# A change to a kernel

A Trainium2 kernel in Tile. Each change is traced through the code before it is run; then its result is given, and at the end why.

## The inputs

From the reference program:

~~~python
kernel_name = 'mk_flamingo_gated_d4_seqx_r4_ef3dc3'
~~~

The reference program's inputs, by name, type and shape:

~~~text
x: float32 [8, 256, 256]
ctx_1024: float32 [8, 256, 256]
mask_1x1xSxS2_bk1: bool [1, 1, 256, 256]
mask_BxS2_bf0: bool [8, 256]
g_xattn: float32 [4]
g_ffn: float32 [4]
L0_xattn_Wq: float32 [256, 256]
L0_xattn_Wk: float32 [256, 256]
L0_xattn_Wv: float32 [256, 256]
L0_xattn_Wo: float32 [256, 256]
L0_ffn_Wr: float32 [256, 8]
L0_ffn_br: float32 [8]
L0_ffn_W_up: float32 [4, 256, 682]
L0_ffn_b_up: float32 [4, 682]
L0_ffn_W_down: float32 [8, 682, 256]
L0_ffn_b_down: float32 [8, 256]
L1_xattn_Wq_w: float32 [256, 256]
L1_xattn_Wq_b: float32 [256]
L1_xattn_Wk_w: float32 [256, 256]
L1_xattn_Wk_b: float32 [256]
L1_xattn_Wv_w: float32 [256, 256]
L1_xattn_Wv_b: float32 [256]
L1_xattn_Wo_w: float32 [256, 256]
L1_xattn_Wo_b: float32 [256]
L1_ffn_rhs: float32 [256, 256]
L2_xattn_wq: float32 [256, 256]
L2_xattn_bq: float32 [256]
L2_xattn_wk: float32 [256, 256]
L2_xattn_bk: float32 [256]
L2_xattn_wv: float32 [256, 256]
L2_xattn_bv: float32 [256]
L2_xattn_wo: float32 [256, 256]
L2_xattn_bo: float32 [256]
L2_ffn_w1_w: float32 [1024, 256]
L2_ffn_w1_s: float32 [1024]
L2_ffn_w2_w: float32 [1024, 256]
L2_ffn_w2_s: float32 [1024]
L2_ffn_h1_w: float32 [1024, 1024]
L2_ffn_h1_s: float32 [1024]
L2_ffn_h2_w: float32 [1024, 1024]
L2_ffn_h2_s: float32 [1024]
L2_ffn_w3_w: float32 [256, 1024]
L2_ffn_w3_s: float32 [256]
L3_xattn_Wq: float32 [256, 256]
L3_xattn_bq: float32 [256]
L3_xattn_Wkv: float32 [256, 512]
L3_xattn_bkv: float32 [512]
L3_xattn_Wo: float32 [256, 256]
L3_xattn_bo: float32 [256]
L3_ffn_router_w: float32 [8, 256]
L3_ffn_w1: float32 [8, 256, 1024]
L3_ffn_w2: float32 [8, 1024, 256]
~~~

## The kernel

This version passes the check below. Parts that the changes do not touch are left out, as marked.

~~~python
import heapq
from contextlib import ExitStack
import numpy as np
import concourse.bass as bass
import concourse.tile as tile
from concourse import mybir
from concourse.masks import make_identity
from concourse._compat import with_exitstack
F32 = mybir.dt.float32
F32R = mybir.dt.float32r
BF16 = mybir.dt.bfloat16
I32 = mybir.dt.int32
# ... lines 13 to 17 left out
P = 128
B, S, D = 8, 256, 256
N = B * S
NT = N // P
H, DK = 16, 16
HP = 32
NG = 4
# ... lines 25 to 39 left out
class Plan:
    SWITCH = 1.3
    def __init__(self, hop, pe, **free):
        self.hop = hop
        self.pe = pe
        self.free, self.waiting = {k: list(range(n)) for k, n in free.items()}, {k: [] for k in free}
        self.queue, self.busy = {e: [] for e in "PDA"}, dict.fromkeys("PDA", 0.0)
        self.happened, self.hoping = set(), {}
        self.events, self.now, self.count, self.alive, self.table = [], 0.0, 0, 0, None
# ... lines 49 to 65 left out
    def obey(self, p, c):
        while c is not None:
# ... lines 68 to 77 left out
            if kind == "some":
                n = min(c[2], len(self.free[what]))
                if n == 0:
                    p[2] = None
                    self.waiting[what].append((p[0], self.count, p, lambda number: [number]))
                    return
                value = [self.free[what].pop(0) for _ in range(n)]
            elif kind == "get":
                if not self.free[what]:
                    p[2] = None
                    self.waiting[what].append((p[0], self.count, p, lambda number: number))
# ... lines 89 to 129 left out
    def run(self, gens):
# ... lines 131 to 135 left out
        assert self.alive == 0, (self.alive, {k: len(v) for k, v in self.waiting.items()}, self.hoping.keys())
@with_exitstack
def flamingo_kernel(ctx: ExitStack, tc: tile.TileContext, a: dict, out: bass.AP):
    nc = tc.nc
    const = ctx.enter_context(tc.tile_pool(name="const", bufs=1))
    xp = ctx.enter_context(tc.tile_pool(name="x", bufs=1))
# ... lines 142 to 150 left out
    def psum_m(name, k=None):
        nonlocal n_m
        if k is None:
            k, n_m = n_m % banks, n_m + 1
        return ps_m.tile([P, 512], F32, tag=f"m{k}", name=name)
    def psum_o(name):
        return psum_m(name) if ps_o is None else ps_o.tile([P, 512], F32, tag="o", name=name)
    def open_psum(stack, n, m, o):
# ... lines 159 to 162 left out
        ps_o = stack.enter_context(tc.tile_pool(name=f"ps_o{n}", bufs=o, space=PSUM)) if o else None
    def open_ffn(stack, l):
        nonlocal sm, rt, big
        sm = stack.enter_context(tc.tile_pool(name=f"ffn_small{l}", bufs=2))
        rt = stack.enter_context(tc.tile_pool(name=f"route{l}", bufs=1))
        big = stack.enter_context(tc.tile_pool(name=f"hidden{l}", bufs=2))
    x_t = []
    for i in range(NT):
        x_t.append(xp.tile([P, D], F32, tag=f"x{i}", name=f"x{i}"))
# ... lines 172 to 206 left out
    cols = const.tile([P, P], I32, tag="cols", name="cols")
    nc.gpsimd.iota(cols, pattern=[[1, P]], base=P, channel_multiplier=-1)
# ... lines 209 to 229 left out
    def load_in(l, n, bias, pool, packed, queue=nc.sync):
# ... lines 231 to 253 left out
    def load_v(l, w, pool):
        w["wv"] = pool.tile([P, 2, D], F32, tag=f"wv{l}", name=f"wv{l}")
        nc.sync.dma_start(out=w["wv"], in_=a[f"wv{l}"].rearrange("(c p) n -> p c n", p=P))
        if l > 0:
            w["vb"] = pool.tile([1, D], F32, tag=f"vb{l}", name=f"vb{l}")
# ... lines 259 to 286 left out
    ctxT = []
# ... lines 288 to 308 left out
        for _ in range(3):
# ... lines 310 to 330 left out
        bank = yield "get", "m"
        yield "P", 0.6
        ps = psum_m(f"lnps{n}_{b}", bank).rearrange("p (c t n) -> p c t n", c=2, t=2)
# ... lines 334 to 338 left out
        bank, ps = yield from turn(n, b, xn, rows)
# ... lines 340 to 354 left out
        ps = ps.rearrange("p (t n) -> p t n", t=2)
# ... lines 356 to 362 left out
                nc.tensor.matmul(ps[:, t, :], ones_f[0:1, :], w["vb"], start=False, stop=True)
        return ps
    def step_x(l, b, w, oT, ng):
        bank = yield "get", "m"
        bias = w.get("ob")
# ... lines 368 to 386 left out
    class KeyLayer:
        def __init__(self, l, w, pool, places):
# ... lines 389 to 391 left out
            for k in range(places):
                if l == 0:
                    V = pool.tile([P, 2, H, HP], F32, tag=f"V{l}_{k}", name=f"V{l}_{k}", bufs=1)
# ... lines 395 to 399 left out
        def through(self, b):
            l, w = self.l, self.w
            place = yield "get", f"layer{l}"
            if l > 0:
                kv = act.tile([P, 2 * NG * S], F32, tag=f"kv{l}", name=f"kv{l}_{b}", bufs=1)
# ... lines 405 to 407 left out
            if l == 0:
                kT = act.tile([P, NG, S], F32, tag=f"kT{l}_{place}", name=f"kT{l}_{b}", bufs=1)
                V = self.V[place]
            else:
                kT = kv[:, 0 : NG * S].rearrange("p (g n) -> p g n", g=NG)
                V = kv[:, NG * S :].rearrange("p (t h d) -> p t h d", t=2, h=H)
            nm = self.nm[place]
            def project(i):
# ... lines 416 to 418 left out
                if l == 0:
                    for c in range(2):
                        nc.tensor.matmul(
                            ps[:, 1, :], w["wk"][:, c, i * P : (i + 1) * P], ctxT[b][:, c, :],
# ... lines 423 to 433 left out
                yield "A", 0.5 * len(groups), None
                for k, g in enumerate(groups):
                    nc.scalar.activation(qT[:, g, :], ps[:, k, :], AF.Identity, bias=w["qb"][:, g : g + 1])
                if l == 0:
                    yield "D", 0.45
                    nc.vector.tensor_scalar(kT[:, i, :], ps[:, 1, :], w["kb"][:, i : i + 1], None, ALU.add)
                yield "put", "m", bank
                yield "set", ("qk", l, b, i)
            def all_values():
                bank = yield "get", "m"
                yield "P", 1.85
                ps = values(l, b, w, psum_m(f"v{l}_{b}", bank))
                yield "D", 0.7
                nc.vector.tensor_copy(V[:, :, :, 0:DK], ps.rearrange("p t (h d) -> p t h d", d=DK))
# ... lines 448 to 451 left out
            for g in range(NG):
# ... lines 453 to 460 left out
                left, take = halves()
                while left:
# ... lines 463 to 485 left out
            for g in range(NG):
# ... lines 487 to 490 left out
                left, take = halves()
                while left:
# ... lines 493 to 510 left out
                yield "start", self.weigh(b, g, n_e, e, V, oT)
# ... lines 512 to 514 left out
            for j in range(4):
                nc.sync.dma_start(
                    out=dn[j * 32 : (j + 1) * 32, :],
                    in_=oT[j * HP + DK : j * HP + DK + 1].rearrange("o g n -> o (g n)").rearrange("o (k c) -> o k c", c=32),
                )
            yield "delay", 3.0
# ... lines 521 to 530 left out
            yield "delay", 2.5
            number = yield "get", "tree"
            R = act.tile([P, NG * S], F32, tag=f"tree{number}", name=f"R{l}_{b}", bufs=1)
            for j in range(4):
                nc.sync.dma_start(out=R[j * HP : (j + 1) * HP, :], in_=rd[j].partition_broadcast(HP))
            yield "delay", 3.0
# ... lines 537 to 550 left out
        def exponentials(self, b, g, k, ps, s, e):
            l = self.l
            yield "A", 1.05, "exp"
# ... lines 554 to 556 left out
        def shift(self, b, gp, qT, nm):
# ... lines 558 to 561 left out
            bank = yield "get", "m"
            yield "P", 0.55
            ps = psum_m(f"nmT{l}_{b}_{gp}", bank)
# ... lines 565 to 571 left out
        def weigh(self, b, g, n_e, e, V, oT):
# ... lines 573 to 575 left out
            bank = yield "get", "m"
            yield "P", 1.05
            po = psum_m(f"av{l}_{b}_{g}", bank)[:, 0:S]
            for kt in range(2):
                for j in range(4):
                    nc.tensor.matmul(
                        po[j * HP : (j + 1) * HP, :], V[:, kt, 4 * g + j, :], e[:, j // 2, j % 2, kt, :],
# ... lines 583 to 585 left out
            yield "A", 0.4, None
# ... lines 587 to 589 left out
    class PackedLayer:
        def __init__(self, l, w):
            self.l, self.w = l, w
        def through(self, b):
            l, w = self.l, self.w
            slot = yield "get", "slot"
            if l == 3:
                yield "await", ("kv3", b)
            kv = act.tile([P, 1280], F32, tag=f"kv_{slot}", name=f"kv{l}_{b}", bufs=1)
            nc.sync.dma_start(out=kv, in_=kvd[l][b])
            kT = kv[:, 0:512].rearrange("p (g n) -> p g n", g=2)
            V = kv[:, 512:].rearrange("p (t h k d) -> p t h k d", t=2, h=8, k=3)
            n_x, xb = yield from normed(2 * l, b)
            qT = act.tile([P, 2, 2, S], F32, tag=f"qT_{slot}", name=f"qT{l}_{b}", bufs=1)
            bank = yield "get", "m"
            yield "P", 1.85
            ps = psum_m(f"q{l}_{b}", bank).rearrange("p (g n) -> p g n", g=2)
# ... lines 607 to 612 left out
            yield "A", 2.2, None
            for g in range(2):
                for k in range(2):
                    nc.scalar.activation(
                        qT[:, g, k, :], ps[:, g, :], AF.Identity, bias=w["qb2"][:, g, k : k + 1], scale=half[:, k : k + 1]
# ... lines 618 to 620 left out
            yield from self.attend(b, qT, kT, V, oT)
            yield from step_x(l, b, w, oT, 2)
            yield "put", "slot", slot
    class HeadLayer(PackedLayer):
        def attend(self, b, qT, kT, V, oT):
            l = self.l
            e, n_e = {}, {}
            def scores(qh, kt):
# ... lines 629 to 631 left out
                left, take = halves()
                while left:
# ... lines 634 to 646 left out
            def copied(qh, kt, i, ps, s):
                yield "A", 1.05, None
# ... lines 649 to 652 left out
            def weights(qh, kt):
# ... lines 654 to 661 left out
                for k in range(2):
                    number = yield "get", "tree"
                    yield "D", 1.25
                    m = act.tile([P, 8, P], F32, tag=f"tree{number}", name=f"hm{l}_{b}_{qh}_{kt}_{k}", bufs=1)
                    if k == 0:
# ... lines 667 to 670 left out
                        yield "A", 1.95, "exp"
# ... lines 672 to 680 left out
            def weigh(qh):
                for kt in range(2):
                    yield "await", ("weights", l, b, qh, kt)
                bank = yield "get", "m"
                yield "P", 1.95
                po = psum_m(f"av{l}_{b}_{qh}", bank)[:, 0:S].rearrange("p (g n) -> p g n", g=2)
                for g in range(2):
                    for kt in range(2):
                        for k in range(2):
                            for j in range(4):
                                nc.tensor.matmul(
                                    po[j * HP : (j + 1) * HP, g, :],
                                    V[:, kt, 4 * g + j, k : k + 2, :].rearrange("p k d -> p (k d)"),
# ... lines 694 to 698 left out
                yield "A", 0.4, None
# ... lines 700 to 707 left out
    class QueryLayer(PackedLayer):
        def __init__(self, l, w, pool):
            super().__init__(l, w)
            self.vz = []
            for k in range(3):
                v = pool.tile([P, 4, 3, DK], F32, tag=f"vz{k}", name=f"vz{l}_{k}", bufs=1)
                nc.gpsimd.memset(v[:, :, 1, :], 0.0)
                self.vz.append(v)
        def attend(self, b, qT, kT, V, oT):
            l = self.l
            def weigh(n, g, kt, n_e, e, m, z):
                for i in range(2):
                    yield "await", ("exponentials", n, i)
                n_v = yield "get", "vz"
# ... lines 722 to 724 left out
                nc.vector.tensor_tensor(
                    v[:, :, 0:3:2, :], V[:, kt, 4 * g : 4 * g + 4, 0:3:2, :],
                    z.unsqueeze(3).to_broadcast([P, 4, 2, DK]), ALU.mult,
                )
                bank = yield "get", "m"
                yield "P", 1.05
                po = psum_m(f"av{l}_{b}_{g}_{kt}", bank)[:, 0:S]
# ... lines 732 to 739 left out
                if kt == 0:
                    yield "A", 0.4, None
# ... lines 742 to 748 left out
            def exponentials(n, i, ps, s, m, z, e):
                yield "D", 1.25
                nc.vector.tensor_reduce(m[:, 2 * i : 2 * i + 2], ps, axis=AX.X, op=ALU.max, negate=True)
                yield "A", 2.85, "exp"
                for jj in range(2):
                    for k in range(2):
                        j = 2 * i + jj
                        nc.scalar.activation(
                            e[:, i, jj, k, :], ps[:, jj, k, :], AF.Exp,
                            bias=m[:, j, k : k + 1], accum_out=z[:, j, k : k + 1],
# ... lines 759 to 761 left out
            for g in range(2):
                for kt in range(2):
# ... lines 764 to 768 left out
                    left, take = halves()
                    while left:
# ... lines 771 to 784 left out
    def halves():
        left = [0, 1]
        def take():
            tiles = yield "some", "s", len(left)
            return [(left.pop(0), s) for s in tiles]
        return left, take
    def keys_and_values(l, b, w, kv):
        ng = NG if l == 2 else 2
        k = kv[:, 0 : ng * S].rearrange("p (g n) -> p g n", g=ng)
        if l == 2:
            mu = lp.tile([1, S], U8, tag="mrow_u8", name=f"mrow_u8{b}")
            nc.sync.dma_start(out=mu, in_=a["mask2"][b : b + 1, :])
            mrow = lp.tile([1, S], BF16, tag="mrow", name=f"mrow{b}")
            nc.gpsimd.tensor_scalar(mrow, mu, BIG, None, ALU.mult)
        for g0 in range(0, ng, 2):
            ps = psum_s(f"k{l}_{b}_{g0}")[:, 0]
            for i in range(2):
                g = g0 + i
                for c in range(2):
                    nc.tensor.matmul(
                        ps[:, i, :], w["wk"][:, c, g * P : (g + 1) * P], ctxT[b][:, c, :],
                        start=(c == 0), stop=(c == 1 and l != 2),
                    )
                if l == 2:
                    nc.tensor.matmul(ps[:, i, :], emask, mrow, start=False, stop=True)
                nc.scalar.activation(k[:, g, :], ps[:, i, :], AF.Identity, bias=w["kb"][:, g : g + 1])
            yield 1700
        ps = values(l, b, w, psum_s(f"v{l}_{b}")[:, 0].rearrange("p t n -> p (t n)"))
        if l == 2:
            nc.scalar.copy(
                kv[:, NG * S :].rearrange("p (t h d) -> p t h d", t=2, h=H)[:, :, :, 0:DK],
                ps.rearrange("p t (h d) -> p t h d", d=DK),
            )
        else:
            V = kv[:, 512:].rearrange("p (t h k d) -> p t h k d", t=2, h=8, k=3)
            for t in range(2):
# ... lines 821 to 826 stand in the diff
        kv = big.tile([P, 4, 2, S], F32, tag="h1", name="kvs3").rearrange("p k c n -> p (k c n)")[:, 0:1280]
        kb = w_pool.tile([P, 2], F32, tag="kb3", name="kb3")
        for g in range(NG):
            nc.sync.dma_start(
                out=kb[(g % 2) * 64 : (g % 2 + 1) * 64, g // 2 : g // 2 + 1],
                in_=a["kb3"][:, g : g + 1].rearrange("(j r) o -> j r o", r=HP)[:, :DK, :],
            )
        for c in range(2):
            nc.sync.dma_start(
                out=wt[:, 0, c, :].rearrange("p (h d) -> p h d", d=DK),
                in_=a["wk3"][c * P : (c + 1) * P, :].rearrange("p (h r) -> p h r", r=HP)[:, :, :DK],
# ... lines 838 to 840 left out
        nc.gpsimd.memset(kv[:, 512:].rearrange("p (t h k d) -> p t h k d", t=2, h=8, k=3)[:, :, :, 1, :], 0.0)
        for b in range(B):
            nc.sync.dma_start(
                out=ctx_t[b // 4][:, b % 4], in_=a["ctxT"][:, b * S : (b + 1) * S].rearrange("(c p) n -> p c n", p=P)
            )
        yield "delay", 14.0
        for b in range(B):
            x = ctx_t[b // 4][:, b % 4]
            bank = yield "get", "m"
            yield "P", 1.85
            ps = psum_m(f"k3_{b}", bank).rearrange("p (g n) -> p g n", g=2)
# ... lines 852 to 856 left out
            yield "A", 1.0, None
            for g in range(2):
                nc.scalar.activation(
                    kv[:, g * S : (g + 1) * S], ps[:, g, :], AF.Identity, bias=kb[:, g : g + 1]
                )
            yield "put", "m", bank
            bank = yield "get", "m"
            yield "P", 2.7
            ps = psum_m(f"v3_{b}", bank).rearrange("p (t n) -> p t n", t=2)
# ... lines 866 to 871 left out
            yield "A", 1.0, None
            V = kv[:, 512:].rearrange("p (t h k d) -> p t h k d", t=2, h=8, k=3)
            for t in range(2):
                nc.scalar.copy(V[:, t, :, 0:3:2, :], ps[:, t, :].rearrange("p (h k d) -> p h k d", k=2, d=DK))
            yield "put", "m", bank
            nc.sync.dma_start(out=kvd[3][b], in_=kv)
            yield "set", ("kv3", b)
            yield "delay", 2.0
# ... lines 880 to 884 left out
    def logits(l, b, xb, wr, lg, br=None):
        bank = yield "get", "m"
        yield "P", 0.95
        ps = psum_m(f"lg{l}_{b}", bank)[:, 0 : 2 * E].rearrange("p (t e) -> p t e", e=E)
# ... lines 889 to 912 left out
    def counts_before(name, oh):
# ... lines 914 to 917 left out
        ps = psum_m(f"before{name}")[:, 0 : NT * E]
# ... lines 919 to 921 left out
    def count_all(name, oh):
# ... lines 923 to 925 left out
        ps = psum_m(f"count{name}")[:, 0:E]
        nc.tensor.matmul(ps, ones_b, c, start=True, stop=True)
        return ps
    def split3(name, src, shape):
        parts = []
        for k in range(3):
            h = rt.tile(shape, BF16, tag=f"sp{k}", name=f"{name}{k}")
            nc.vector.tensor_copy(h, src)
            parts.append(h)
# ... lines 935 to 940 left out
    def ffn0(ctx, l, rows, acc, lg, fill):
        nonlocal fw
# ... lines 943 to 947 left out
        nc.sync.dma_start(out=bd, in_=a["bd0"].partition_broadcast(P))
        wus, wds = [], []
        def load_group(g):
# ... lines 951 to 953 left out
            for e in range(2):
                t = fw.tile([P, len(F0C), D], F32, tag="wb", bufs=3, name=f"wd{g}_{e}")
                full = (F0 // P) * P
                src = a["wd0"][2 * g + e]
                nc.sync.dma_start(out=t[:, 0 : F0 // P, :], in_=src[0:full].rearrange("(c p) n -> p c n", p=P))
# ... lines 959 to 964 stand in the diff
        pT = rt.tile([P, N], F32, tag="pT", name="pT")
        for q in range(2):
            ps = psum_s(f"pT{q}").rearrange("p a b n -> p (a b n)")
            for k in range(8):
                i = 8 * q + k
                w = rt.tile([P, J, E], F32, tag="prr", name=f"prr{i}", bufs=3)
                nc.vector.tensor_copy(w, pr[:, i, :].unsqueeze(1).to_broadcast([P, J, E]))
                nc.tensor.transpose(ps[:, k * P : (k + 1) * P], w.rearrange("p j e -> p (j e)"), ident)
# ... lines 973 to 979 stand in the diff
            ge = rt.tile([P, N], BF16, tag="ge", name=f"ge{r}")
            cnt = rt.tile([P, 1], F32, tag="cnt", name=f"cnt{r}", bufs=2)
# ... lines 982 to 984 left out
            ps = psum_m(f"digit{r}")[:, 0:1]
            nc.tensor.matmul(ps, same_e, ok, start=True, stop=True)
            take = rt.tile([P, 1], I32, tag="take", name=f"take{r}", bufs=2)
            if shift > 0:
                nc.vector.tensor_scalar(take, ps, 1.0, float(1 << shift), ALU.subtract, ALU.mult)
# ... lines 990 to 996 stand in the diff
        nc.vector.tensor_copy(thf, ps[:, 0:E])
        sel = rt.tile([P, NT, E], BF16, tag="sel", name="sel")
        eq = rt.tile([P, NT, E], BF16, tag="eq", name="eq")
# ... lines 1000 to 1016 stand in the diff
        nc.vector.scalar_tensor_tensor(place, late, -float(P), rank, ALU.mult, ALU.add)
        nc.vector.scalar_tensor_tensor(place, place, 1.0, sel, ALU.add, ALU.mult)
        nc.vector.tensor_scalar(place, place, 1.0, None, ALU.subtract)
        minus = rt.tile([P, NT, E], F32, tag="minus", name="minus0")
        nc.vector.tensor_scalar(minus, place, -1.0, None, ALU.mult)
# ... lines 1022 to 1037 stand in the diff
                    nc.vector.tensor_scalar(oh, iota_b, place[:, i, e : e + 1], None, ALU.is_equal)
                nc.tensor.matmul(
                    ps[:, e * 4 : (e + 1) * 4], oh, vals[:, i, e].rearrange("p b v -> p (b v)"),
# ... lines 1041 to 1044 left out
        ids = rt.tile([P, 2 * E], I32, tag="ids", name="ids0")
        nc.vector.scalar_tensor_tensor(ids, lists[:, :, 1], float(P), lists[:, :, 0], ALU.mult, ALU.add)
        sg = rt.tile([P, 2 * E], F32, tag="sg", name="sg0")
        fill(2)
        def gather(g):
            gT = big.tile([P, 2, 512], F32, tag="gT", name=f"gT{g}")
            for k in range(4):
# ... lines 1052 to 1059 left out
                ps = psum_m(f"gTp{s}")[:, 0:D].rearrange("p (c n) -> p c n", c=2)
# ... lines 1061 to 1064 left out
        def up(g, gT, wu):
            mid = big.tile([P, len(F0C), 512], F32, tag="mid", name=f"mid{g}")
            for fc, (f0, fn) in enumerate(F0C):
# ... lines 1068 to 1070 left out
                nc.scalar.activation(mid[:fn, fc, :], ps[:fn], AF.Silu, bias=bu[:fn, g, fc : fc + 1])
# ... lines 1072 to 1089 left out
        for g in range(4):
            mid, wd_g = up(g, gT, wu), wd
            if g < 3:
# ... lines 1093 to 1099 stand in the diff
        r = sm.tile([P, 1], F32, tag="qr", name=f"qr{name}", bufs=4)
        nc.vector.reciprocal(r, scale_out)
        t = sm.tile([P, D], F32, tag="qt", name=f"qt{name}", bufs=1)
# ... lines 1103 to 1107 left out
    def ffn1_operand():
        rT = sm.tile([P, 2, D], F32, tag="rT", name="rT", bufs=1)
        nc.sync.dma_start(out=rT, in_=a["rhs1T"].rearrange("(c p) n -> p c n", p=P))
        yield "delay", 70.0
# ... lines 1112 to 1116 left out
        for c in range(2):
            bank = yield "get", "m"
# ... lines 1119 to 1129 left out
        bank = yield "get", "m"
        yield "P", 1.0
        ps = psum_m("sb1", bank)[:, 0:D]
# ... lines 1133 to 1137 left out
    def ffn1(b):
        yield "get", "ffn1"
# ... lines 1140 to 1142 left out
        for t in range(2):
            i = 2 * b + t
            xq.append(sm.tile([P, D], BF16, tag="xq", name=f"xq{i}"))
            sc.append(sm.tile([P, 1], F32, tag="xsc", name=f"xsc{i}"))
# ... lines 1147 to 1149 left out
        for t in range(2):
            bank = yield "get", "m"
# ... lines 1152 to 1156 left out
            yield "A", 0.4, None
            xqT.append(sm.tile([P, 2, P], BF16, tag="xqT", name=f"xqTs{i}"))
            nc.scalar.copy(xqT[t], ps)
            yield "put", "m", bank
        for t in range(2):
            bank = yield "get", "m"
            yield "P", 0.35
            i = 2 * b + t
            po = psum_m(f"f1_{i}", bank)[:, 0:D]
# ... lines 1166 to 1168 left out
            q = sm.tile([P, D], F32, tag="qt", name=f"qo{i}", bufs=1)
            nc.vector.scalar_tensor_tensor(q, po, sc[t], sb1, ALU.mult, ALU.mult)
            nc.vector.tensor_tensor(x_t[i], x_t[i], q, ALU.add)
# ... lines 1172 to 1193 stand in the diff
        nc.vector.tensor_reduce(low, bits, axis=AX.X, op=ALU.max)
        some = pool.tile([P, 1], BF16, tag="some", name="some", bufs=1)
        nc.vector.tensor_scalar(some, low, 0.0, None, ALU.is_gt)
        bank = yield "get", "m"
        yield "P", 0.3
        ps = psum_m("inexact", bank)[:, 0:1]
        nc.tensor.matmul(ps, ones_b, some, start=True, stop=True)
# ... lines 1201 to 1203 left out
    def ffn2(b, scl, s3, exact):
        yield "get", "ffn2_in"
# ... lines 1206 to 1210 left out
        if exact:
            bank, ps = yield from turn(5, b, xn)
            yield "A", 0.6, None
# ... lines 1214 to 1229 left out
        yield "get", "ffn2"
# ... lines 1231 to 1234 left out
        def load_in(q):
            return [
                load(f"{n}_{b}_{q}", [P, 2, 256], a[f"{n}_2T"][:, q * 256 : (q + 1) * 256]) for n in ("w1", "w2")
# ... lines 1238 to 1245 left out
        todo = [lambda q=q: load_in(q) for q in range(4)]
        todo += [lambda wn=wn, q=q: load_mid(wn, q) for wn in ("h1_2T", "h2_2T") for q in range(4)]
        todo.append(load_out)
        ahead = [todo.pop(0)()]
        def next_weights():
            if todo:
                ahead.append(todo.pop(0)())
            return ahead.pop(0)
# ... lines 1254 to 1257 left out
        def split(x, h, q):
            if exact:
                lo, hi = [t[:, 2 * q : 2 * q + 2, :].rearrange("p c n -> p (c n)") for t in h]
                x = x.rearrange("p c n -> p (c n)")
                yield "A", 0.62, None
# ... lines 1263 to 1265 left out
        def finish(k, q, h, ps, banks_f):
            x = h[0][:, 2 * q : 2 * q + 2, :]
            if exact:
                yield "get", "hq"
            yield "A", 0.95, "silu" if k == 0 else "gelu"
# ... lines 1271 to 1294 left out
        for q in range(4):
            wt = next_weights()
            ps, banks_f = [], []
            for k in range(2):
                yield "get", "f"
                banks_f.append((yield "get", "m"))
                yield "P", 4 * len(parts) * us, None, "low"
                ps.append(psum_m(f"w{k}_{b}_{q}", banks_f[k]).rearrange("p (f n) -> p f n", f=2))
# ... lines 1303 to 1316 left out
        for k, wn in ((2, "h1_2T"), (3, "h2_2T")):
            parts = h
            hd = hidden(wn)
            for q in range(4):
                wt = next_weights()
                yield "get", "f"
                bank = yield "get", "m"
                ps = None
                for f in range(2):
                    for c2 in range(4):
                        yield "await", ("hidden", b, 0 if k == 2 else 2, c2)
                        yield "P", 2 * len(parts) * us, None, "low"
                        if ps is None:
                            ps = psum_m(f"{wn}p_{b}_{q}", bank).rearrange("p (f n) -> p f n", f=2)
# ... lines 1331 to 1341 left out
        yield "get", "f"
        bank = yield "get", "m"
        po = None
        for t in range(2):
            for c2 in range(4):
                yield "await", ("hidden", b, 3, c2)
                yield "P", 2 * len(parts) * us, None, "low"
                if po is None:
                    po = psum_m(f"w3p_{b}", bank).rearrange("p (f n) -> p f n", f=2)
# ... lines 1351 to 1366 left out
    def ffn3(ctx, l, rows, acc, lg):
        nonlocal fw
# ... lines 1369 to 1373 left out
        pp = ctx.enter_context(tc.tile_pool(name="pairs3", bufs=1))
# ... lines 1375 to 1407 left out
        ps = psum_m("count3")[:, 0 : 2 * E]
# ... lines 1409 to 1416 left out
        before = psum_m("before3")[:, 0 : 2 * NT * E].rearrange("p (k t e) -> p k t e", k=2, e=E)
        nc.tensor.matmul(before, tri_b, one, start=True, stop=False)
        nc.tensor.matmul(before, ones_b, last[:, :, Z:, :], start=False, stop=True)
        nb_i = rt.tile([P, E], I32, tag="nb_i", name="nb_i")
# ... lines 1421 to 1437 left out
        slot = rt.tile([P, 2, NT], F32, tag="slot", name="slot")
        nc.vector.tensor_reduce(slot, w, axis=AX.X, op=ALU.add)
        nc.vector.tensor_tensor(slot, slot, pos, ALU.add)
        slot_i = rt.tile([P, 2 * NT], I32, tag="slot_i", name="slot_i")
        nc.vector.tensor_copy(slot_i, slot.rearrange("p k t -> p (k t)"))
        hb_i = rt.tile([P, 2 * NT], I32, tag="hb_i", name="hb_i")
        low_i = rt.tile([P, 2 * NT], I32, tag="low_i", name="low_i")
# ... lines 1445 to 1462 left out
        ps = psum_o("lists3")[:, 0 : 2 * HB]
        at = []
        for j in range(2 * NT):
            at.append(pp.tile([P, P], BF16, tag=f"at{j}", name=f"at{j}"))
            if j % 8 in (1, 4, 6):
                nc.scalar.activation(at[j], iota_b, AF.Abs, bias=minus[:, j : j + 1])
                nc.scalar.activation(at[j], at[j], AF.Relu, bias=ones_f[:, 0:1], scale=-1.0)
# ... lines 1470 to 1478 left out
        src = rt.tile([P, HB], I32, tag="src", name="src3")
# ... lines 1480 to 1485 left out
        be = rt.tile([1, B3], F32, tag="be", name="be")
        nc.vector.tensor_reduce(be, ended, axis=AX.X, op=ALU.add)
        be_i = rt.tile([1, B3], I32, tag="be_i", name="be_i")
        nc.vector.tensor_scalar(be_i, be, float(E - 1), None, ALU.min)
        used_i = rt.tile([1, 1], I32, tag="used_i", name="used_i")
# ... lines 1491 to 1495 left out
        dst = rt.tile([P, HB], I32, tag="dst", name="dst3")
# ... lines 1497 to 1531 left out
        def gather(j):
            gT = big.tile([P, 2, 256], F32, tag="gT", name=f"g3T{j}")
            for k in range(2):
# ... lines 1535 to 1540 left out
                ps = psum_m(f"g3Tp{s}")[:, 0:D].rearrange("p (c n) -> p c n", c=2)
# ... lines 1542 to 1602 left out
    nan2 = const.tile([P, B], F32, tag="nan2", name="nan2")
    inexact = const.tile([P, 1], I32, tag="inexact", name="inexact")
    kvd = {
        l: [dram.tile([P, n], F32, tag=f"kv{l}_{b}", name=f"kvd{l}_{b}") for b in range(B)]
# ... lines 1607 to 1609 left out
    with ExitStack() as A:
        open_psum(A, 0, 4, 0)
        lp = A.enter_context(tc.tile_pool(name="lnA", bufs=2))
        kp = A.enter_context(tc.tile_pool(name="keepA", bufs=1))
        wkv = {}
        def finish_rest(ob):
            yield "delay", 55.0
# ... lines 1617 to 1620 left out
        def attention0(mask_rows):
            nonlocal act, sm
            n = "A" if mask_rows == 1 else "B"
            with ExitStack() as A0:
                act = A0.enter_context(tc.tile_pool(name=f"act{n}", bufs=2))
                wp = A0.enter_context(tc.tile_pool(name=f"w_attn{n}", bufs=1))
                sm = A0.enter_context(tc.tile_pool(name=f"sm{n}", bufs=2))
                if mask_rows == 1:
                    load_context(kp, 0, nc.scalar)
                w0 = load_in(0, "wk", "kb", wp, False)
                w0.update(load_in(0, "wq", "qb", wp, False, nc.scalar))
                mu = wp.tile([1, S], U8, tag="mask_row", name="mask0_row_u8")
                nc.sync.dma_start(out=mu, in_=a["mask0"][0:1, :])
                L0 = KeyLayer(0, w0, wp, 3)
                if mask_rows == 1:
                    L0.mrow = wp.tile([1, S], BF16, tag="mrow0", name="mrow0")
                    nc.gpsimd.tensor_scalar(L0.mrow, mu, BIG, None, ALU.mult)
                    load_x((2, 3))
                    load_context(kp, 1)
                load_v(0, w0, wp)
                if mask_rows == 1:
                    load_x((4, 5))
                    load_context(kp, 2)
                load_o(0, w0, wp, False)
                masks = {}
                for name in ("mask0", "mask0T"):
                    masks[name] = wp.tile([P, 2, 256], U8, tag=f"u_{name}", name=f"{name}_u8")
                    nc.sync.dma_start(out=masks[name], in_=a[name].rearrange("(t p) k -> p t k", p=P))
                row_all = wp.tile([P, S], U8, tag="row_all", name="row_all")
                nc.sync.dma_start(out=row_all, in_=a["mask0"][0:1, :].partition_broadcast(P))
                u2 = wp.tile([P, B, S], U8, tag="mask2_u8", name="mask2_u8")
                nc.sync.dma_start(out=u2, in_=a["mask2"].partition_broadcast(P))
                if mask_rows > 1:
                    L0.mb, L0.mbT = [wp.tile([P, 2, 256], BF16, tag=f"b_{name}", name=f"{name}_b") for name in masks]
                    for o, m in zip((L0.mb, L0.mbT), masks.values()):
                        nc.vector.tensor_scalar(o, m, BIG, None, ALU.mult)
                else:
                    wr0.append(load_router(0, kp, "Wr0"))
                    nc.sync.dma_start(out=br0, in_=a["br0"].partition_broadcast(P))
                    for b in range(3, B):
                        load_x((2 * b, 2 * b + 1))
                        load_context(kp, b)
# ... lines 1663 to 1668 stand in the diff
                    yield "D", 0.4
                    m01 = wp.tile([P, 2, 256], BF16, tag="mask_b", name="mask_b")
                    nc.vector.tensor_copy(m01, masks["mask0T"])
                    bank = yield "get", "m"
                    yield "P", 0.5
                    ps = psum_m("masked0", bank)[:, 0:S]
# ... lines 1675 to 1677 left out
                    nan0 = wp.tile([P, S], F32, tag="nan0", name="nan0")
# ... lines 1679 to 1688 left out
                    yield "delay", 10.0
                    yield "D", 2.8
                    nc.vector.tensor_reduce(nan2, u2, axis=AX.X, op=ALU.min)
                    nc.vector.tensor_scalar(nan2, nan2, -1.0, 1.0, ALU.mult, ALU.add)
# ... lines 1693 to 1699 stand in the diff
                    some = wp.tile([P, 1], BF16, tag="differs", name="differs")
                    nc.vector.tensor_reduce(some, m.rearrange("p t k -> p (t k)"), axis=AX.X, op=ALU.max)
                    bank = yield "get", "m"
                    yield "P", 0.3
                    ps = psum_m("rows_differ", bank)[:, 0:1]
# ... lines 1705 to 1708 left out
                def through0(b):
                    yield "get", "batch0"
                    yield from L0.through(b)
                    yield "put", "batch0"
                    yield from rows_and_logits(0, b, rows[0], acc0, wr0[0], lg, br0)
                plan = Plan(0.2, 1.0, m=4, s=2, batch0=3, layer0=3, xn=2, xnT=2, e=3, tree=1)
# ... lines 1715 to 1723 stand in the diff
        with tc.If(nc.values_load(rows_differ[0:1, 0:1], min_val=0, max_val=1) > 0):
# ... lines 1725 to 1745 stand in the diff
        nonlocal lp, act, fw, sm, big
        n = "C" if exact else "G"
        with ExitStack() as C:
# ... lines 1749 to 1751 left out
            wp = C.enter_context(tc.tile_pool(name=f"w_attn{n}", bufs=1))
            L1 = HeadLayer(1, w_head)
            L2, L3 = KeyLayer(2, {}, wp, 1), QueryLayer(3, {}, wp)
            fw = C.enter_context(tc.tile_pool(name=f"w_ffn{n}", bufs=4))
            sm = C.enter_context(tc.tile_pool(name=f"sm{n}", bufs=2))
            big = C.enter_context(tc.tile_pool(name=f"hidden{n}", bufs=2))
            L2.nan = nan2
            wr3 = []
            scl = wp.tile([P, 4, 8], F32, tag="scl", name="scl")
            s3 = wp.tile([P, D], F32, tag="s3", name="s3")
            def load_late():
                L2.w.update(load_qo(2, wp, False))
                nc.sync.dma_start(out=scl, in_=a["s2"])
                nc.sync.dma_start(out=s3, in_=a["s2_3"].partition_broadcast(P))
                L3.w.update(load_qo(3, wp, True))
                wr3.append(load_router(3, wp, "Wr3T"))
                yield "delay", 60.0
# ... lines 1769 to 1771 left out
            def through(b):
                if b > 1:
                    yield "delay", 15.0
# ... lines 1775 to 1782 left out
            plan = Plan(
                0.5, 1.1, m=4, s=2, f=3, slot=2, layer2=1, ffn1=1, ffn2=1, ffn2_in=1, xn=2, xnT=2, e=5, tree=1, vz=3, hq=2,
            )
            with tc.manual_schedule(engines={mybir.EngineType.PE, mybir.EngineType.DVE, mybir.EngineType.Activation}):
                gens = [through(b) for b in range(B)]
                if exact:
                    gens += [keys_and_values_3(wp), load_late()]
                else:
                    gens.append(load_late())
                    plan.happened.update(("kv3", b) for b in range(B))
                plan.run(gens)
# ... lines 1794 to 1797 left out
def _padded_heads(w):
    o = np.zeros((w.shape[0], H, HP), w.dtype)
    o[:, :, :DK] = w.reshape(-1, H, DK)
    return o.reshape(w.shape[0], H * HP)
def _padded_bias(b, one):
    o = np.zeros((H, HP), np.float32)
    if b is not None:
        o[:, :DK] = b.reshape(H, DK)
    o[:, one] = 1.0
    return o.reshape(NG, 4 * HP).T
def _layout(i):
    f = {k: np.asarray(v) for k, v in i.items()}
    d = {
        "x": f["x"].reshape(N, D),
        "ctxT": f["ctx_1024"].reshape(N, D).T,
# ... lines 1813 to 1820 left out
    attn.append(tuple(t for n in "qkvo" for t in (f[f"{p}W{n}_w"].T, f[f"{p}W{n}_b"])))
    p = "L2_xattn_"
    attn.append(tuple(t for n in "qkvo" for t in (f[f"{p}w{n}"].T, f[f"{p}b{n}"])))
    p = "L3_xattn_"
    wkv, bkv = f[p + "Wkv"], f[p + "bkv"]
    attn.append(
        (f[p + "Wq"], f[p + "bq"], wkv[:, :D], bkv[:D], wkv[:, D:], bkv[D:], f[p + "Wo"], f[p + "bo"])
    )
    for l, (wq, bq, wk, bk, wv, bv, wo, bo) in enumerate(attn):
        d[f"wq{l}"], d[f"wk{l}"] = _padded_heads(wq), _padded_heads(wk)
        d[f"wv{l}"], d[f"wo{l}"] = wv, _padded_heads(wo.T).T
        d[f"qb{l}"], d[f"kb{l}"] = _padded_bias(bq, R_KEYMASK), _padded_bias(bk, R_MAX)
        if l > 0:
            d[f"vb{l}"], d[f"ob{l}"] = bv.reshape(1, D), bo.reshape(1, D)
# ... lines 1835 to 1840 left out
    for n in ("w1", "w2", "h1", "h2", "w3"):
        d[f"{n}_2T"] = f[f"L2_ffn_{n}_w"].T
# ... lines 1843 to 1849 left out
def kernel(**inputs):
# ... lines 1851 to 1863 left out
    return r.results[0]["out_dram"].reshape(B, S, D)
~~~

## The check

Each version is built for the chip and then run in the instruction-level simulator with its race detector on. The run must end, and the outputs must be finite and agree with the reference within bounds. A version can fail by a data race, a semaphore race, a deadlock, NaN or inf, wrong values, a read of memory that it has not written, or a refusal by the build. The simulator fills memory that was never written with NaN and refuses most reads of bytes that still belong to an earlier tile. Tile gives a tile its slot at its first write; tiles of one tag take their slots in the order in which the code first writes them, while other ready work may be reordered; a deadlock over slots is found when the kernel is built.

## Change 1, to the kernel above

~~~diff
--- before.py
+++ after.py
@@ -821,6 +821,42 @@
                 nc.scalar.copy(V[:, t, :, 0:3:2, :], ps[:, t, :].rearrange("p (h k d) -> p h k d", k=2, d=DK))
         nc.sync.dma_start(out=kvd[l][b], in_=kv)
         yield 2600
+    def keys_and_values_1(todo, plan, vb, w, kv):
+        yield "delay", 50.0
+        V = kv[:, 512:].rearrange("p (t h k d) -> p t h k d", t=2, h=8, k=3)
+        while len(todo) > 1:
+            b = todo.pop(0)
+            bank = yield "get", "m"
+            yield "P", 1.85, None, "low"
+            ps = psum_m(f"k1_{b}", bank).rearrange("p (g n) -> p g n", g=2)
+            for g in range(2):
+                for c in range(2):
+                    nc.tensor.matmul(
+                        ps[:, g, :], w["wk"][:, c, g * P : (g + 1) * P], ctxT[b][:, c, :], start=(c == 0), stop=(c == 1)
+                    )
+            yield "A", 1.0, None
+            for g in range(2):
+                nc.scalar.activation(
+                    kv[:, g * S : (g + 1) * S], ps[:, g, :], AF.Identity, bias=w["kb"][:, g : g + 1]
+                )
+            yield "put", "m", bank
+            bank = yield "get", "m"
+            yield "P", 1.85, None, "low"
+            ps = psum_m(f"v1_{b}", bank).rearrange("p (t n) -> p t n", t=2)
+            for t in range(2):
+                for c in range(2):
+                    nc.tensor.matmul(
+                        ps[:, t, :], ctxT[b][:, c, t * P : (t + 1) * P], w["wv"][:, c, :], start=(c == 0), stop=(c == 1)
+                    )
+            yield "D", 0.9
+            for t in range(2):
+                nc.vector.tensor_tensor(
+                    V[:, t, :, 0:3:2, :], ps[:, t, :].rearrange("p (h k d) -> p h k d", k=2, d=DK),
+                    vb.rearrange("p (h k d) -> p h k d", k=2, d=DK), ALU.add,
+                )
+            yield "put", "m", bank
+            nc.sync.dma_start(out=kvd[1][b], in_=kv)
+            yield "delay", 8.0
     def keys_and_values_3(w_pool):
         ctx_t = [big.tile([P, 4, 2, S], F32, tag="h0", name=f"ctx3_{k}") for k in range(2)]
         wt = big.tile([P, 4, 2, S], F32, tag="h1", name="wkv3")
@@ -959,6 +995,7 @@
                 nc.sync.dma_start(out=t[0 : F0 - full, F0 // P, :], in_=src[full:F0])
                 wd.append(t)
             return wu, wd
+        fill(2)
         pr = router(0, lg)
         nc.sync.dma_start(out=rows.rearrange("(t p) n -> p t n", p=P)[:, :, D:], in_=pr)
         J = P // E
@@ -973,7 +1010,7 @@
             nc.scalar.copy(pT[:, q * 1024 : (q + 1) * 1024], ps)
         th = rt.tile([P, 1], I32, tag="th", name="th")
         nc.vector.memset(th, 0)
-        fill(4)
+        fill(1)
         for r, shift in enumerate(SHIFTS):
             cand = rt.tile([P, 1], I32, tag="cand", name=f"cand{r}", bufs=2)
             nc.vector.tensor_tensor(cand, th, digits[:, r : r + 1], ALU.bitwise_or)
@@ -990,7 +1027,7 @@
             else:
                 nc.vector.tensor_scalar(take, ps, 4.0, 0.25, ALU.subtract, ALU.mult)
             nc.vector.tensor_tensor(th, th, take, ALU.bitwise_or)
-            fill(2)
+            fill(1)
         ps = psum_m("thT")[:, 0:P]
         nc.tensor.transpose(ps, th.bitcast(F32).to_broadcast([P, P]), ident)
         thf = rt.tile([P, E], F32, tag="thf", name="thf")
@@ -1000,17 +1037,17 @@
         nc.vector.tensor_tensor(sel, pr, bc_t(thf), ALU.is_gt)
         nc.vector.tensor_tensor(eq, pr, bc_t(thf), ALU.is_equal)
         ps = count_all("_gt", sel)
-        fill(3)
+        fill(1)
         need = rt.tile([P, E], F32, tag="need", name="need")
         nc.vector.tensor_scalar(need, ps, -1.0, float(TOPK0), ALU.mult, ALU.add)
         rank = counts_before("_eq", eq)
-        fill(2)
+        fill(1)
         first = rt.tile([P, NT, E], BF16, tag="first", name="first_eq")
         nc.vector.tensor_tensor(first, rank, bc_t(need), ALU.is_lt)
         nc.vector.tensor_tensor(first, first, eq, ALU.mult)
         nc.vector.tensor_tensor(sel, sel, first, ALU.add)
         rank = counts_before("_sel", sel)
-        fill(2)
+        fill(1)
         late = rt.tile([P, NT, E], BF16, tag="late", name="late")
         nc.vector.tensor_scalar(late, rank, float(P), None, ALU.is_ge)
         place = rt.tile([P, NT, E], F32, tag="place", name="place")
@@ -1022,16 +1059,15 @@
         vals = rt.tile([P, NT, E, 2, 2], BF16, tag="vals", name="vals0")
         early = rt.tile([P, NT, E], BF16, tag="early", name="early")
         nc.vector.tensor_scalar(early, late, -1.0, 1.0, ALU.mult, ALU.add)
-        fill(6)
+        fill(2)
         for b, m in enumerate((early, late)):
             nc.vector.tensor_scalar(vals[:, :, :, b, 0], m, part_f, None, ALU.mult)
             nc.vector.tensor_tensor(vals[:, :, :, b, 1], m, iota_t.unsqueeze(2).to_broadcast([P, NT, E]), ALU.mult)
         ps = psum_o("lists0")[:, 0 : E * 4]
         for e in range(E):
-            fill(1)
             for i in range(NT):
                 oh = rt.tile([P, P], BF16, tag="oh", name=f"oh{e}_{i}", bufs=6)
-                if i % 4 == 2:
+                if i % 5 == 2:
                     nc.scalar.activation(oh, iota_b, AF.Abs, bias=minus[:, i, e : e + 1])
                     nc.scalar.activation(oh, oh, AF.Relu, bias=ones_f[:, 0:1], scale=-1.0)
                 else:
@@ -1093,7 +1129,7 @@
                 wu, wd = load_group(g + 1)
                 gT = gather(g + 1)
             down(g, mid, wd_g)
-        fill(100)
+        fill(100, 0)
     def quantise(name, dst, src, scale_out):
         nc.vector.tensor_reduce(scale_out, src, axis=AX.X, op=ALU.max, apply_absolute_value=True)
         nc.vector.tensor_scalar(scale_out, scale_out, 1e-12, 1.0 / 127.0, ALU.max, ALU.mult)
@@ -1172,22 +1208,22 @@
             yield "put", "m", bank
         yield "put", "ffn1"
     def inexact_weights(pool):
-        bits = pool.tile([P, 512], I32, tag="bits", name="bits", bufs=1)
+        bits = pool.tile([P, 256], I32, tag="bits", name="bits", bufs=1)
         nc.gpsimd.memset(bits, 0)
-        yield "delay", 60.0
+        yield "delay", 45.0
         pieces = [
-            a[f"{n}_2T"].rearrange("(p k) n -> p (k n)", p=P)[:, c * 512 : (c + 1) * 512]
+            a[f"{n}_2T"].rearrange("(p k) n -> p (k n)", p=P)[:, c * 256 : (c + 1) * 256]
             for n, rows_n, cols in TERNARY
-            for c in range(rows_n * cols // P // 512)
+            for c in range(rows_n * cols // P // 256)
         ]
         ahead = []
-        for c in range(len(pieces) + 1):
+        for c in range(len(pieces) + 2):
             if c < len(pieces):
-                ahead.append(pool.tile([P, 512], F32, tag="wcheck", name=f"check_{c}", bufs=2))
+                ahead.append(pool.tile([P, 256], F32, tag="wcheck", name=f"check_{c}", bufs=3))
                 nc.sync.dma_start(out=ahead[-1], in_=pieces[c])
-            if c > 0:
-                yield "delay", 4.0
-                yield "D", 0.7
+            if c > 1:
+                yield "delay", 0.8
+                yield "D", 0.4
                 nc.vector.tensor_tensor(bits, bits, ahead.pop(0).bitcast(I32), ALU.bitwise_or)
         nc.vector.tensor_scalar(bits, bits, LOW, None, ALU.bitwise_and)
         low = pool.tile([P, 1], F32, tag="low", name="low", bufs=1)
@@ -1663,6 +1699,7 @@
                     ob = load_biases(wp)
                     w_head.update(load_qo(1, const, True))
                     wkv.update({l: load_kv(l, kp, l != 2) for l in (1, 2)})
+                    nc.sync.dma_start(out=vb1, in_=a["vb1"].partition_broadcast(P))
                 L0.nan = wp.tile([P, 32], F32, tag="nanc", name="nanc")
                 def keyless():
                     yield "delay", 30.0
@@ -1693,7 +1730,7 @@
                     nc.vector.reciprocal(nan2, nan2)
                     nc.vector.tensor_scalar(nan2, nan2, 0.0, None, ALU.mult)
                     yield "D", 1.5
-                    m = wp.tile([P, 2, 256], BF16, tag="differ", name="differ")
+                    m = wp.tile([P, 2, 256], BF16, tag="mask_b", name="differ")
                     nc.vector.tensor_tensor(
                         m, masks["mask0"], row_all.unsqueeze(1).to_broadcast([P, 2, 256]), ALU.not_equal
                     )
@@ -1715,9 +1752,14 @@
                 gens = [*(through0(b) for b in range(B)), keyless()]
                 if mask_rows == 1:
                     gens += [later_constants(), finish_rest(ob), ffn1_operand(), inexact_weights(wp)]
+                    gens.append(keys_and_values_1(todo, plan, vb1, wkv[1], kvs[1]))
                 with tc.manual_schedule(engines={mybir.EngineType.PE, mybir.EngineType.DVE, mybir.EngineType.Activation}):
                     plan.run(gens)
         rows_differ = kp.tile([P, 1], I32, tag="rows_differ", name="rows_differ")
+        kvs = {1: kp.tile([P, 1280], F32, tag="kv1", name="kvs1")}
+        nc.gpsimd.memset(kvs[1][:, 512:].rearrange("p (t h k d) -> p t h k d", t=2, h=8, k=3)[:, :, :, 1, :], 0.0)
+        vb1 = kp.tile([P, D], F32, tag="vb1", name="vb1")
+        todo = list(range(B))
         wr0 = []
         br0 = kp.tile([P, E], F32, tag="br", name="br0")
         attention0(1)
@@ -1725,21 +1767,21 @@
             load_x(range(NT))
             attention0(S)
         kvp = A.enter_context(tc.tile_pool(name="kvs", bufs=1))
-        kvs = {}
-        for l in (1,):
-            kvs[l] = kvp.tile([P, 1280], F32, tag=f"kv{l}", name=f"kvs{l}")
-            nc.gpsimd.memset(
-                kvs[l][:, 512:].rearrange("p (t h k d) -> p t h k d", t=2, h=8, k=3)[:, :, :, 1, :], 0.0
-            )
         kvs[2] = kvp.tile([P, 2 * NG * S], F32, tag="kv2", name="kvs2")
         pad_values(kvs[2][:, NG * S :].rearrange("p (t h d) -> p t h d", t=2, h=H))
+        left = 2 * len(todo) + 3 * B
         def all_keys_and_values():
+            for b in todo:
+                yield from keys_and_values(1, b, wkv[1], kvs[1])
             for b in range(B):
-                for l in (1, 2):
-                    yield from keys_and_values(l, b, wkv[l], kvs[l])
+                yield from keys_and_values(2, b, wkv[2], kvs[2])
         work = all_keys_and_values()
-        def fill(n):
-            for _ in range(n):
+        def fill(n, keep=6):
+            nonlocal left
+            for _ in range(min(n, left - keep)):
+                next(work)
+                left -= 1
+            if left == 0:
                 next(work, None)
         ffn0(1, rows[0], acc0, lg, fill)
     def late(exact):
~~~

### Trace

1. The diff, hunk by hunk.
 - New `keys_and_values_1`: "m" banks, `kvs[1]`, `vb`, `kvd[1][b]`.
 - `ffn0`: `fill` counts change, and one-hots go to ScalarE for `i % 5 == 2`.
 - Last call becomes `fill(100, 0)`.
 - `inexact_weights`: 256-column pieces, `wcheck` bufs 3, pop from `c > 1`.
 - `attention0`: DMA into `vb1`; `differ` takes tag `mask_b`; one more generator in `gens`.
 - Before `attention0(1)`: `kp` tiles `kv1` and `vb1`, a memset, and `todo`.
 - After the If: `kvs[1]` creation removed; `left`, the work generator and `fill` rewritten.

2. Operands of the new generator. `ps` is one bank, [P,512] fp32, viewed as 2 × 256. Group 0 runs c=0,1 with start then stop, then group 1. Group 1's start clears the `has_written` bits of the bank (the Trainium skill, PSUM page) but not data, and group 0 has finished by then, so its sums survive. The DVE add has one PSUM input and one SBUF input, which is the permitted form. Shapes: `V[:, t, :, 0:3:2, :]` is [P,8,2,16]; `ps[:, t, :]` and `vb` give 8·2·16 = 256. They match.

3. Does the `k=1` column of `kvs[1]` hold data when the DMA stores all 1280 columns? `nc.gpsimd.memset(kvs[1][:, 512:]...[:, :, :, 1, :], 0.0)` precedes `attention0(1)`. Keys fill 0:512, and the adds fill k=0 and k=2. Every column has a writer.

4. Reuse of `kvs[1]` over batches. Trip b=0 stores to `kvd[1][0]`; trip b=1 writes keys over it. It is one tile, so Tile's access tracking orders the ScalarE and DVE writes after the store's read. The `yield "delay", 8.0` only shapes the plan. Trips b=0..6 pop, and `len(todo) > 1` stops at `[7]`.

5. Count of pieces left. For l=1 `keys_and_values` yields once in `range(0, 2, 2)` and once at the end: 2. For l=2 it yields 2 + 1 = 3. `left = 2*1 + 3*8 = 26` equals the real number. `fill(n)` stops at 6 left; `fill(100, 0)` runs `min(100, left)` and then the exhausted `next(work, None)`. All kv tiles of l=1 and l=2 get written out before `late`.

6. `inexact_weights`. c=0 and c=1 load tiles 0 and 1. c=2 loads tile 2 and pops 0. c=3 loads tile 3 into tile 0's slot, whose OR has already been written. c=len pops len−2; c=len+1 pops len−1. The number of pops equals len, and at most 3 tiles are live against bufs=3. `bits` is memset whole at 256 columns.

7. Tag `mask_b` now serves `m01` and `differ`, both [P,2,256] BF16, one buffer. `m01` is copied and the "masked0" product is placed before `nan2`, and only afterwards is `m` written in the same generator. The matmul lines are left out, yet their place in the code is earlier than `m`. No later printed use of `m01` appears.

8. Tags of the new `kp` tiles. `kv1` in `kp`: no other printed `kp` tile has it; the `act` tag `kv{l}` of KeyLayer is another pool. `vb1` is `kp.tile([P, D], F32, tag="vb1", name="vb1")`. Who else uses tag `vb1` in `kp`? `load_v(l, w, pool)` prints `if l > 0: w["vb"] = pool.tile([1, D], F32, tag=f"vb{l}", name=f"vb{l}")`. For l=1 that is tag `vb1`. `wkv.update({l: load_kv(l, kp, l != 2) for l in (1, 2)})` hands over `kp`. The body of `load_kv` is left out, but `values(l, b, w, ...)` with `wkv[1]` reads `w["vb"]`, and the only printed line creating that key is the one in `load_v`. `kp` has `bufs=1`, so both tiles claim one slot.

9. First writes in code order. The bias DMA of `w["vb"]` (call it A) comes with `wkv.update`. The next line, `nc.sync.dma_start(out=vb1, ...)` (B), is the first write of the new tile. The `kp.tile()` call earlier does not take the slot; the write does. A therefore holds the slot, and B waits until every accessor of A is done.

10. Who reads A last? `todo` still holds 7, and `all_keys_and_values` runs `keys_and_values(1, 7, wkv[1], kvs[1])`, whose `values` has the matmul `nc.tensor.matmul(ps[:, t, :], ones_f[0:1, :], w["vb"], start=False, stop=True)`. That lies in `ffn0`, after `attention0(1)` and after the `tc.If` on `rows_differ`.

11. Who needs B? The DVE adds of `keys_and_values_1` for b=0..6 inside `attention0(1)`. They hold an "m" bank until they have read it, and later attention matmuls on PE reuse that bank. PE and DVE are under `manual_schedule`, so their order is fixed. The chain closes: B's DMA waits for A's b=7 matmul; that matmul stands on PE behind attention matmuls needing a bank freed by the add; the add waits for B. Moreover the If cannot start before the attention yields `rows_differ`, and it precedes the b=7 matmul.

12. Could another order escape? Writing B first would free it after b=6's add, but tiles of one tag are first written in code order, and A's is first. Without the b=7 remainder A would have no late reader, but `while len(todo) > 1` always leaves one.

13. Space. In attention `kp` grows 5120 + 1024 bytes (less if the tag is shared); `bits` gives back 1024, `wcheck` 4096 − 3072 = 1024, and `differ` 1024. Net growth is about 3 KiB at most; the total cannot be formed.

14. One-hots. The ScalarE set becomes i = 2, 7, 12 with the same two formulas, so the values do not change. `fill(2)` before `router` writes its own `psum_s` tiles, and `kvs[2]` exists by then.

15. Weighing. The arithmetic, counts, PSUM groups and reuse of `kvs[1]` hold. The single fault is tag `vb1` in the one-buffer pool `kp`, where two tiles live across each other and the second cannot get its slot. It depends on the hidden `load_kv` using `load_v`, which the printed key `vb` strongly indicates. The forecast is a slot deadlock found at build.

Verdict before the run: it deadlocks (chance of passing: 8 in 100).

### Result

The version deadlocked.

~~~text
DeadlockException: Deadlock detected!
Tile vb1_168 (needed by I-289, InstDMACopy from kernel.py::1702) is waiting for a slot of tag 'vb1' (without tag= or offset=, a tile's tag is its name) of pool 'keepA' (bufs=1); all of that tag's slots are held by vb1_279.
Tile mrow_u84_6256 (needed by I-6257, InstDMACopy from kernel.py::796) is waiting for a slot of tag 'mrow_u8' of pool 'lnA' (bufs=2); all of that tag's slots are held by mrow_u82_6101, mrow_u83_6168.
Tile mrow2_6103 (needed by I-6104, InstTensorScalarPtr from kernel.py::798) is waiting for a slot of tag 'mrow' of pool 'lnA' (bufs=2); all of that tag's slots are held by mrow0_5969, mrow1_6036.
Tile check_12_811 (needed by I-812, InstDMACopy from kernel.py::1223) is waiting for a slot of tag 'wcheck' of pool 'w_attnA' (bufs=3); all of that tag's slots are held by check_10_787, check_11_791, check_9_768.
Tile sc0_1_1_0_846 (needed by I-847, InstMatmult from kernel.py::505) is waiting for a slot of tag 's1' of pool 'ps_s0' (bufs=1); all of that tag's slots are held by mx0_2_0_0_828.
If the tiles on a line above must be live at the same time, raise bufs= for their tag or give some of them another tag.
  line 1903, in kernel: with tile.TileContext(nc) as tc:
~~~

## Trying a fix

Steps 8 to 11 of the trace found this fault. The message confirms them: `vb1_168`, filled by I-289 at line 1702, waits for the one `vb1` slot of `keepA`, which `vb1_279` holds. The new broadcast tile needs a tag of its own.

~~~diff
--- before.py
+++ after.py
@@ -1759,5 +1759,5 @@
         kvs = {1: kp.tile([P, 1280], F32, tag="kv1", name="kvs1")}
         nc.gpsimd.memset(kvs[1][:, 512:].rearrange("p (t h k d) -> p t h k d", t=2, h=8, k=3)[:, :, :, 1, :], 0.0)
-        vb1 = kp.tile([P, D], F32, tag="vb1", name="vb1")
+        vb1 = kp.tile([P, D], F32, tag="vb1_all", name="vb1_all")
         todo = list(range(B))
         wr0 = []
~~~

With its own tag the broadcast takes its slot without waiting for batch 7, so the adds can free their banks; the other waits in the message likely follow from that one. Separate tags keep the old [1, D] tile beside the new one, at most 1024 more bytes per partition in `kp`. The space total cannot be formed, and a shortage there or a second hidden wait is the remaining risk. Chance of passing: 87 in 100.

The patched version passed the check.

The patched version passed, so a tag of its own for the broadcast tile cures the fault for the check, and no second wait or shortage of space showed. It was not run on a chip. The change keeps all its overlap and gives up only space. That the other tile is the [1, D] one of `load_v` rests on the left-out body of `load_kv`.

## Why change 1 failed

The deciding rule comes from the check's description and the build's message: tiles of one tag share its slots, the first written takes the slot, and with one buffer the next waits for the last use of the first. Here that last use lies after work that needs the second tile. Before the change the bias tile was the only printed user of its tag in `kp`, so its late reader in `ffn0` held nobody up.

On a chip. The build stops while the instructions are being ordered, so no program exists and nothing reaches a chip.

The trace in hindsight. The forecast of a slot deadlock was right. Steps 8 to 11 decided it. Recounted, 2 + 3·8 = 26 pieces, one-hots 2, 7, 12 and 6144 − 3072 = 3072 bytes all hold. Step 8 rested on the left-out body of `load_kv`; the message's tag and pool, and the pass of the patched version with only the tag and name altered, bear that reading out. Step 11 drew the PE link through an "m" bank, whereas the message shows a PE instruction waiting on tag `s1` of `ps_s0`; the "m" link is not named there. The loop that step 12 names stayed as it was in the patched version, so the tag alone was enough. The trace named no second fault, and none showed.

To carry over. When a change adds a tile to a pool, compare its tag with every tag used in that pool, those that helper functions build by f-string included. Where more tiles share the tag than `bufs` allows, check whether the last reader of an earlier-written tile comes after work that needs a later one.
